# A change to a kernel

A Trainium2 kernel in Tile for eight cores. Each change is traced through the code before it is run; then its result is given, and at the end why.

## The inputs

From the reference program:

~~~python
kernel_name = 'mk_recurrent_d1_jaxref_r4_70e197'
~~~

The reference program's inputs, by name, type and shape, before any split over the cores:

~~~text
L0_attn_input: bfloat16 [8, 1024, 256]
L0_attn_Wq: bfloat16 [256, 256]
L0_attn_Wk: bfloat16 [256, 256]
L0_attn_Wv: bfloat16 [256, 256]
L0_attn_Wo: bfloat16 [256, 256]
L0_attn_bo: bfloat16 [256]
L0_ffn_g1: bfloat16 [256]
L0_ffn_w_qkv: bfloat16 [256, 768]
L0_ffn_w_o: bfloat16 [256, 256]
L0_ffn_g2: bfloat16 [256]
L0_ffn_w_router: bfloat16 [256, 8]
L0_ffn_w1: bfloat16 [8, 256, 512]
L0_ffn_w2: bfloat16 [8, 512, 256]
~~~

## The kernel

This version passes the check below. Parts that the changes do not touch are left out, as marked.

~~~python
import math
import ml_dtypes
import numpy as np
import concourse.bass as bass
import concourse.tile as tile
from concourse import mybir
from concourse.kernels.custom_comms import mesh
BF = mybir.dt.bfloat16
FH = mybir.dt.float16
F32 = mybir.dt.float32
I32 = mybir.dt.int32
AF = mybir.ActivationFunctionType
OP = mybir.AluOpType
AX = mybir.AxisListType
GROUP = [list(range(8))]
T, E, H, D, NT, NE, CAP, SL, WN = 1024, 256, 16, 16, 8, 8, 320, 64, 96
def input_shard_spec():
    return {"L0_attn_input": (("core_a", "core_b", "hbm"), None, None)}
def _tables():
    t = np.arange(T, dtype=np.float64)
    th = 10000.0 ** (-np.arange(0, E, 2, dtype=np.float64) / E)
    al = t[:, None] * th[None]
# ... lines 23 to 26 left out
    c32 = np.concatenate(
        [
# ... lines 29 to 32 left out
            np.tile(np.arange(1, 8, dtype=np.float64)[None], (128, 1)),
# ... lines 34 to 36 left out
            np.tile(1.0 - np.arange(8, dtype=np.float64)[None] * 2.0**-20, (128, 1)),
# ... lines 38 to 42 left out
    c16 = np.concatenate(
        [
# ... lines 45 to 48 left out
            np.tile(np.arange(1, 129, dtype=np.float64)[None], (128, 1)),
            np.tile(-np.arange(1, 129, dtype=np.float64)[None], (128, 1)),
# ... lines 51 to 56 left out
def bc(ap, shape, ax):
    return ap.unsqueeze(ax).to_broadcast(shape)
def newton_rsqrt(nc, wk, v, n, name):
    V = nc.vector
    y = wk.tile([128, n], F32, name="rs_y" + name)
    t = wk.tile([128, n], F32, name="rs_t" + name)
    V.tensor_scalar(t[:].bitcast(I32), v.bitcast(I32), 1, None, OP.logical_shift_right)
    V.tensor_scalar(y[:].bitcast(I32), t[:].bitcast(I32), -1.0, 1597463007.0, OP.mult, OP.add)
    for _ in range(3):
        V.scalar_tensor_tensor(t[:], y[:], -0.5, y[:], OP.mult, OP.mult)
        V.tensor_mul(t[:], t[:], v)
        V.scalar_tensor_tensor(y[:], t[:], 1.5, y[:], OP.add, OP.mult)
    return y
def capacity(tc, nc, moe, wk, psM, jtab, ones, trim1, gsend):
    V, A, G, PE = nc.vector, nc.scalar, nc.gpsimd, nc.tensor
    yield 4.5
    gall = moe.tile([128, 8, NT], F32, name="gall")
    mesh.tile_mesh_alltoall_device(tc, gall[:], gsend[:], replica_groups=GROUP)
    gf = gall[:].rearrange("p r n -> p (r n)")
    lo = moe.tile([128, 1], F32, name="lo")
    V.memset(lo[:], 0.0)
    w = 1.0 / 8.0
    thr = wk.tile([128, 7], F32, name="thr")
    V.tensor_scalar(thr[:], jtab, w, None, OP.mult)
    for it in range(6):
        ge = moe.tile([128, 7, 64], BF, name="ge")
        V.tensor_tensor(ge[:], bc(gf, [128, 7, 64], 1), bc(thr[:], [128, 7, 64], 2), OP.is_ge)
        ct = wk.tile([128, 7], BF, name="ct")
        with nc.allow_low_precision("counts up to 64 are exact"):
            V.reduce_sum(ct[:], ge[:], AX.X)
        pc = psM.tile([128, 7], F32, name="psC", tag="m")
        yield 1.3 if it == 0 else 1.7
        PE.matmul(pc[:], lhsT=ones, rhs=ct[:], start=True, stop=True)
        nxt = wk.tile([128, 7], F32, name="thn")
        V.tensor_scalar(nxt[:], jtab, w / 8.0, lo[:], OP.mult, OP.add)
        jj = wk.tile([128, 7], F32, name="jj")
        js = wk.tile([128, 1], F32, name="js")
        V.tensor_scalar(jj[:], pc[:], float(CAP) - 0.5, 0.0, OP.is_ge, OP.add, accum_out=js[:])
        thr = wk.tile([128, 7], F32, name="thr")
        V.scalar_tensor_tensor(thr[:], js[:].to_broadcast([128, 7]), w, nxt[:], OP.mult, OP.add)
        V.scalar_tensor_tensor(lo[:], js[:], w, lo[:], OP.mult, OP.add)
        w /= 8.0
    hi = wk.tile([128, 1], F32, name="hi")
    V.tensor_scalar(hi[:], lo[:], w * 8.0, None, OP.add)
    gt = moe.tile([128, 64], BF, name="gt")
    ngr = wk.tile([128, 1], F32, name="ngr")
    V.tensor_scalar(gt[:], gf, hi[:], 0.0, OP.is_ge, OP.add, accum_out=ngr[:])
    ngb = wk.tile([128, 1], BF, name="ngb")
    V.tensor_copy(ngb[:], ngr[:])
    eqv = moe.tile([128, 64], BF, name="eqv")
    V.scalar_tensor_tensor(eqv[:], gf, lo[:], gt[:], OP.is_ge, OP.subtract)
    yield 1.2
    pe_ = psM.tile([128, 132], F32, name="psE", tag="m")
# ... lines 110 to 112 left out
    ngt = wk.tile([128, 1], F32, name="ngt")
    V.tensor_scalar(ngt[:], pe_[:, 128:129], -1.0, float(CAP) - 0.5, OP.mult, OP.add)
    ex = moe.tile([128, 64], F32, name="ex")
    V.tensor_copy(ex[:], pe_[:, 64:128])
    cum = moe.tile([128, 64], F32, name="cum")
# ... lines 118 to 121 left out
    gret = moe.tile([128, 8, NT], F32, name="gret")
    V.tensor_mul(gret[:].rearrange("p r n -> p (r n)"), cum[:], gf)
    gsel = moe.tile([128, NE, NT], F32, name="gsel")
    mesh.tile_mesh_alltoall_device(tc, gsel[:], gret[:], replica_groups=GROUP)
    return gsel
def token_ranks(nc, moe, psM, tri, ones, gsel):
    V, A, G, PE = nc.vector, nc.scalar, nc.gpsimd, nc.tensor
    gne = gsel[:].rearrange("p e n -> p n e")
    sel = moe.tile([128, NT, NE], BF, name="sel")
    V.tensor_scalar(sel[:], gne, 0.0, None, OP.is_gt)
    gh = moe.tile([128, NT, NE], FH, name="gh")
    V.tensor_copy(gh[:], gne)
    yield 1.3
    pz = psM.tile([128, NT + 1, NE], F32, name="psZ", tag="m")
# ... lines 136 to 139 left out
def expert_masks(nc, moe, iotas, pidx, tot):
    V, G = nc.vector, nc.gpsimd
    ta = tot[:].rearrange("p (a two) -> p two a", two=2)[:, 0]
    mk = [moe.tile([128, 4, 128], BF, name="mk%d" % z) for z in range(2)]
    hA = moe.tile([128, 4], F32, name="hA")
    V.tensor_scalar(hA[:], ta, pidx, None, OP.is_ge)
    V.tensor_tensor(mk[0][:], bc(iotas[0], [128, 4, 128], 1), bc(ta, [128, 4, 128], 2), OP.is_le)
    G.tensor_scalar(mk[1][:], mk[0][:], -1.0, 1.0, OP.mult, OP.add)
    return mk, hA
def experts(nc, moe, psM, iotas, e16, slot, xf, gh, masks, w1, w2, ohT, ye):
    V, A, G, PE = nc.vector, nc.scalar, nc.gpsimd, nc.tensor
    oh = moe.tile([128, NT, 4, 128], FH, name="oh")
    G.memset(oh[:, :, :, WN:128], 0.0)
    hr = [moe.tile([128, 4, 128], BF, name="hr%d" % z) for z in range(2)]
# ... lines 154 to 156 left out
    for n in range(NT):
        sn = slot[:, n, :].rearrange("p (a two) -> p two a", two=2)
        shape = [128, 4, WN]
        o2 = moe.tile(shape, FH, name="oh2%d" % (n % 2))
# ... lines 161 to 164 left out
    xeT = moe.tile([128, 2, 4, 128], BF, name="xeT")
    pgs = [psM.tile([128, 512], F32, name="psG", tag="m") for c in range(2)]
# ... lines 167 to 174 left out
    pg = psM.tile([128, 4, 2], F32, name="psg", tag="m")
# ... lines 176 to 180 left out
    gp = moe.tile([128, 4, 2], F32, name="gp")
    V.tensor_copy(gp[:], pg[:])
    gs = moe.tile([128, 4], F32, name="gs")
# ... lines 184 to 186 left out
    for p in range(4):
        ps = psM.tile([128, T], FH, name="psOT", tag="m")
# ... lines 189 to 193 left out
    for p in range(4):
        for z in range(2):
            ph = psM.tile([128, 4, WN], F32, name="psH", tag="m")
# ... lines 197 to 202 left out
        py = psM.tile([128, E], F32, name="psYE", tag="m")
# ... lines 204 to 209 left out
def careful(tc, nc, ins, out, c32_d, c16_d, e16_d, rot_d):
    V, A, G, PE = nc.vector, nc.scalar, nc.gpsimd, nc.tensor
    from contextlib import ExitStack
    with ExitStack() as st:
        pool = lambda name, bufs=1, **kw: st.enter_context(tc.tile_pool(name="z" + name, bufs=bufs, **kw))
        per = pool("per")
        wk = pool("wk", 2)
        psM = pool("psM", 3, space=bass.MemoryType.PSUM)
        psS = pool("psS", 2, space=bass.MemoryType.PSUM)
        xs = per.tile([128, NT, E], BF, name="zxs")
        nc.sync.dma_start(out=xs[:], in_=ins["L0_attn_input"][0, :, :].rearrange("(n p) e -> p n e", p=128))
        c32 = per.tile([128, c32_d.shape[1]], F32, name="zc32")
        nc.sync.dma_start(out=c32[:], in_=c32_d[:, :])
        c16 = per.tile([128, c16_d.shape[1]], BF, name="zc16")
        nc.sync.dma_start(out=c16[:], in_=c16_d[:, :])
        e16 = per.tile([128, 128], FH, name="ze16")
        nc.sync.dma_start(out=e16[:], in_=e16_d[:, :])
        gb = {}
        for n in ("L0_attn_bo", "L0_ffn_g1", "L0_ffn_g2"):
            gb[n] = per.tile([128, E], BF, name="z" + n)
# ... lines 230 to 233 left out
        identf = per.tile([128, 128], F32, name="zidf")
        V.tensor_copy(identf[:], ident)
        xn = per.tile([128, NT, E], F32, name="zxn")
        x2 = per.tile([128, NT, E], F32, name="zx2")
        y = per.tile([128, NT, E], F32, name="zy")
        so = per.tile([128, NT, E], F32, name="zso")
        aT = per.tile([128, 2, T], F32, name="zaT")
        xf = per.tile([128, NT, E], FH, name="zxf")
        gsend = per.tile([128, NE, NT], F32, name="zgsend")
        mv = per.tile([128, NT, 2], F32, name="zmv")
        sv = per.tile([128, NT], F32, name="zsv")
        def square_mean(src):
            for n in range(NT):
                sq = wk.tile([128, E], F32, name="zsq")
                V.scalar_tensor_tensor(sq[:], src[:, n, :], 1.0 / E, src[:, n, :], OP.mult, OP.mult, accum_out=sv[:, n : n + 1])
            V.tensor_scalar(sv[:], sv[:], 1e-6, None, OP.add)
            return newton_rsqrt(nc, wk, sv[:], NT, "z")
        def transposed(src, dst):
            for c in range(2):
                for n in range(NT):
                    ps = psM.tile([128, 128], F32, name="zpt", tag="m")
                    PE.matmul(ps[:], lhsT=src[:, n, 128 * c : 128 * c + 128], rhs=identf[:], start=True, stop=True)
                    V.tensor_copy(dst[:, c, 128 * n : 128 * n + 128], ps[:])
        def project(w, width, use):
            for n in range(NT):
                ps = psM.tile([128, width], F32, name="zpp", tag="m")
                for c in range(2):
                    PE.matmul(ps[:], lhsT=aT[:, c, 128 * n : 128 * n + 128], rhs=w[:, c, :], start=c == 0, stop=c == 1)
                use(n, ps)
        def attend(q, k, v):
            for h in range(H):
                hs = slice(D * h, D * h + D)
                qT = wk.tile([D, T], F32, name="zqT")
                kT = wk.tile([D, T], F32, name="zkT")
                for src, dst in ((q, qT), (k, kT)):
                    for b in range(2):
                        ps = psM.tile([D, 512], F32, name="zph", tag="m")
# ... lines 271 to 273 left out
                for n in range(NT):
                    w = 128 * n + 128
                    S = psS.tile([128, T], F32, name="zS", tag="S")
# ... lines 277 to 279 left out
                    sb = wk.tile([128, T], F32, name="zsb")
                    V.tensor_copy(sb[:, 0:w], S[:, 0:w])
                    G.affine_select(sb[:, w - 128 : w], sb[:, w - 128 : w], pattern=[[-1, 128]], compare_op=OP.is_ge, fill=-1.0e30, base=0, channel_multiplier=1)
                    m = wk.tile([128, 2], F32, name="zm")
                    V.reduce_max(m[:, 0:1], sb[:, 0:w], AX.X)
                    V.tensor_scalar(m[:, 0:1], m[:, 0:1], -0.25, None, OP.mult)
                    A.activation(sb[:, 0:w], sb[:, 0:w], AF.Exp, bias=m[:, 0:1], scale=0.25, accum_out=m[:, 1:2])
                    pT = wk.tile([128, NT, 128], F32, name="zpT")
                    for b in range(0, n + 1, 4):
                        e = min(n + 1, b + 4)
                        ps = psM.tile([128, 4, 128], F32, name="zpP", tag="m")
# ... lines 291 to 293 left out
                    acc = psM.tile([128, D], F32, name="zac", tag="m")
                    for j in range(n + 1):
                        PE.matmul(acc[:], lhsT=pT[:, j, :], rhs=v[:, j, hs], start=j == 0, stop=j == n)
                    V.reciprocal(m[:, 1:2], m[:, 1:2])
                    V.tensor_scalar(y[:, n, hs], acc[:], m[:, 1:2], None, OP.mult)
        for n in range(NT):
            bst = wk.tile([128, 6], F32, name="zbst")
# ... lines 301 to 306 left out
        with tc.tile_pool(name="zatt", bufs=1) as ap:
            q, k, v, hn = (ap.tile([128, NT, E], F32, name="zatt%d" % i) for i in range(4))
            wt = ap.tile([128, 2, E], F32, name="zwt")
            wb = ap.tile([128, 2, 3 * E], BF, name="zwb")
            rot = ap.tile([128, rot_d.shape[1]], BF, name="zrot")
            nc.sync.dma_start(out=rot[:], in_=rot_d[:, :])
            cosL, sinL = (rot[:, 1024 * i : 1024 * i + 1024].rearrange("p (n f) -> p n f", n=NT) for i in range(2))
            def o_weight(name):
                nc.sync.dma_start(out=wb[:, :, 0:E], in_=ins[name][:, :].rearrange("(c p) e -> p c e", p=128))
                ps = psM.tile([128, 2, E], BF, name="zpw", tag="m")
                for ic in range(2):
                    for oc in range(2):
                        PE.transpose(ps[:, ic, 128 * oc : 128 * oc + 128], wb[:, oc, 128 * ic : 128 * ic + 128], ident)
                V.tensor_copy(wt[:], ps[:])
            def rotate(dst, src, pairs, cs, sn, n):
                a, b = (src[:, n, :].rearrange("p (g f two) -> p two g f", f=pairs, two=2)[:, i] for i in range(2))
                da, db = (dst[:, n, :].rearrange("p (g f two) -> p two g f", f=pairs, two=2)[:, i] for i in range(2))
                shape = [128, E // 2 // pairs, pairs]
                c, z = bc(cs[:, n, :], shape, 1), bc(sn[:, n, :], shape, 1)
                t = [wk.tile(shape, F32, name="zr%d%d" % (pairs, i)) for i in range(4)]
                V.tensor_mul(t[0][:], a, c)
                V.tensor_mul(t[1][:], b, z)
                V.tensor_mul(t[2][:], b, c)
                V.tensor_mul(t[3][:], a, z)
                V.tensor_sub(da, t[0][:], t[1][:])
                V.tensor_add(db, t[2][:], t[3][:])
# ... lines 333 to 368 left out
            def gate(n, ps):
                m = wk.tile([128, 2], F32, name="zm")
                V.reduce_max(m[:, 0:1], ps[:], AX.X)
                pr = wk.tile([128, NE], F32, name="zpr")
                V.tensor_scalar(pr[:], ps[:], m[:, 0:1], None, OP.subtract)
                A.activation(pr[:], pr[:], AF.Exp, accum_out=m[:, 1:2])
                pt = wk.tile([128, NE], F32, name="zptt")
                V.tensor_mul(pt[:], pr[:], tie)
                m8 = wk.tile([128, NE], F32, name="zm8")
                V.max(m8[:], pt[:])
                V.reciprocal(m[:, 1:2], m[:, 1:2])
                V.tensor_scalar(pr[:], pr[:], m[:, 1:2], None, OP.mult)
                V.scalar_tensor_tensor(gsend[:, :, n], pt[:], m8[:, 1:2], pr[:], OP.is_ge, OP.mult)
            project(wt[:, :, 0:NE], NE, gate)
        def run(steps):
            while True:
                try:
                    next(steps)
                except StopIteration as e:
                    return e.value
        moe = pool("moe")
        w1 = moe.tile([128, NE, 2, 512], BF, name="zw1")
        w2 = moe.tile([128, NE, 4, E], BF, name="zw2")
# ... lines 392 to 396 left out
        rank = moe.tile([128, NT, NE], F32, name="zrank")
        V.tensor_copy(rank[:], pz[:, 0:NT, :])
        tot = moe.tile([128, NE], F32, name="ztot")
        V.memset(tot[:], float(SL))
        masks = expert_masks(nc, moe, iotas, pidx, tot)
        ohT = moe.tile([128, 4, T], FH, name="zohT")
        ye = moe.tile([128, 4, E], FH, name="zye")
        for rnd in range(CAP // SL):
            now = moe.tile([128, NT, NE], F32, name="znow")
            V.tensor_scalar(now[:], rank[:], 1.0 - SL * rnd, None, OP.add)
            ok = moe.tile([128, NT, NE], F32, name="zok")
            V.scalar_tensor_tensor(ok[:], now[:], 0.5, sel[:], OP.is_ge, OP.mult)
            V.scalar_tensor_tensor(ok[:], now[:], SL + 0.5, ok[:], OP.is_le, OP.mult)
            slot = moe.tile([128, NT, NE], BF, name="zslot")
# ... lines 411 to 414 left out
            for n in range(NT):
                ps = psM.tile([128, E], F32, name="zps2", tag="m")
# ... lines 417 to 419 left out
        for n0 in range(0, NT, 2):
            ob = moe.tile([128, 2, E], BF, name="zob")
            for n in range(n0, n0 + 2):
                th = wk.tile([128, E], F32, name="zth")
# ... lines 424 to 427 left out
            rv = moe.tile([128, 8, 2 * E], BF, name="zrv")
# ... lines 429 to 431 left out
def kernel(tc, ins, outs):
    nc = tc.nc
    out = outs[0]
    V, A, G, PE = nc.vector, nc.scalar, nc.gpsimd, nc.tensor
# ... lines 436 to 439 left out
    with ExitStack() as whole, ExitStack() as st:
        flp = whole.enter_context(tc.tile_pool(name="flp", bufs=1))
        pool = lambda name, bufs=1, **kw: st.enter_context(tc.tile_pool(name=name, bufs=bufs, **kw))
        per = pool("per")
        flag = flp.tile([1, 1], I32, name="flag")
        ppool = pool("pp", 6)
        wk = pool("wk", 2)
# ... lines 447 to 450 left out
        xs = per.tile([128, NT, E], BF, name="xs")
        xin = ins["L0_attn_input"][0, :, :].rearrange("(n p) e -> p n e", p=128)
        ffn_cm = tc.tile_pool(name="ffn", bufs=1, side="right")
        ffn = ffn_cm.__enter__()
        pre_cm = tc.tile_pool(name="pre", bufs=1)
        pre = pre_cm.__enter__()
        wp2_cm = tc.tile_pool(name="wp2", bufs=2)
        wp2 = wp2_cm.__enter__()
        g1cb = per.tile([128, 2], BF, name="g1cb")
        with nc.allow_non_contiguous_dma("512 bytes"):
            G.dma_start(out=g1cb[:], in_=ins["L0_ffn_g1"][:].rearrange("(c p) -> p c", p=128))
        c16 = per.tile([128, c16_np.shape[1]], BF, name="c16t")
        wqkv = pre.tile([128, 2, 3 * E], BF, name="wqkv")
# ... lines 464 to 467 left out
        c32 = per.tile([128, c32_np.shape[1]], F32, name="c32t")
        nc.sync.dma_start(out=c32[:], in_=c32_d[:, :])
        nc.sync.dma_start(out=xs[:, 4:8, :], in_=xin[:, 4:8, :])
        rot = pre.tile([128, rot_np.shape[1]], BF, name="rott")
        e16 = per.tile([128, 128], FH, name="e16t")
        nc.sync.dma_start(out=e16[:], in_=e16_d[:, :])
        wraw = {}
        for n in ("q", "k", "v", "o"):
            w = pre.tile([128, 2, E], BF, name="wraw" + n)
# ... lines 477 to 479 left out
        wof = per.tile([128, 2, E], BF, name="wof")
        nc.sync.dma_start(out=wof[:], in_=ins["L0_ffn_w_o"][:, :].rearrange("(c p) e -> p c e", p=128))
        wr = per.tile([128, 2, NE], BF, name="wr")
        nc.sync.dma_start(out=wr[:], in_=ins["L0_ffn_w_router"][:, :].rearrange("(c p) e -> p c e", p=128))
        g2b = per.tile([128, E], BF, name="g2b")
        nc.sync.dma_start(out=g2b[:], in_=ins["L0_ffn_g2"][:].partition_broadcast(128))
        g2cb = per.tile([128, 2], BF, name="g2cb")
        with nc.allow_non_contiguous_dma("512 bytes"):
            nc.sync.dma_start(out=g2cb[:], in_=ins["L0_ffn_g2"][:].rearrange("(c p) -> p c", p=128))
        bob = per.tile([128, E], BF, name="bob")
# ... lines 490 to 508 left out
        g1c = per.tile([128, 2], F32, name="g1c")
        V.tensor_copy(g1c[:], g1cb[:])
        g2c = per.tile([128, 2], F32, name="g2c")
        def rsqrt(v, n, name):
            return newton_rsqrt(nc, wk, v, n, name)
        mv = per.tile([128, NT, 2], F32, name="mv")
        lnr, nmr = [], []
        def stats(hf):
            for n in range(4 * hf, 4 * hf + 4):
                stt = wk.tile([128, 6], F32, name="bst")
# ... lines 519 to 521 left out
            ve = wk.tile([128, 8], F32, name="ve")
# ... lines 523 to 525 left out
            m = per.tile([128, 4], F32, name="nmr%d" % hf)
# ... lines 527 to 529 left out
        xn = ffn.tile([128, NT, E], F32, name="xn")
        xnb = pre.tile([128, 4, 2, 128], BF, name="xnb")
        rx = pre.tile([128, 4, 2, 128], BF, name="rx")
        l0T = pre.tile([128, 4, 512], BF, name="l0T")
        wT = {}
        for n in ("q", "k"):
            wT[n] = pre.tile([128, 2, H, 32], BF, name="wT" + n)
        wT["v"] = pre.tile([128, 2, E], BF, name="wTv")
        wT["o"] = per.tile([128, 2, E], BF, name="wTo")
        def l0_weights():
# ... lines 540 to 542 left out
            for n in ("q", "k", "v", "o"):
                ps = psM.tile([128, 2, E], BF, name="psWT", tag="m")
# ... lines 545 to 555 left out
        def normalised(hf):
            for j in range(4):
                n = 4 * hf + j
                G.tensor_scalar(xn[:, n, :], xs[:, n, :], lnr[hf][:, j : j + 1], nmr[hf][:, j : j + 1], OP.mult, OP.add)
        def l0_rope(hf):
# ... lines 561 to 566 left out
            ta = wp2.tile([128, 4, 128], BF, name="ropa")
            tb = wp2.tile([128, 4, 128], BF, name="ropb")
# ... lines 569 to 571 left out
            ta2 = wp2.tile([128, 4, 128], BF, name="ropa")
            tb2 = wp2.tile([128, 4, 128], BF, name="ropb")
# ... lines 574 to 577 left out
        kT = per.tile([128, 4, T], BF, name="kT")
        VL = per.tile([128, NT, H, 17], BF, name="VL")
        VF = ffn.tile([128, NT, H, 17], FH, name="VF")
        G.memset(VL[:, :, :, 16:17], 1.0)
        G.memset(VF[:, :, :, 16:17], 1.0)
        def check(rs, part):
            rc = wk.tile([128] + list(rs.shape[1:]), F32, name="rc%d" % part)
            V.tensor_scalar(rc[:], rs, 2.0**-100, 2.0**100, OP.max, OP.min)
            V.scalar_tensor_tensor(rc[:], rc[:], 1.0, rs, OP.mult, OP.is_equal, accum_out=good[:, part : part + 1])
        def l0_pre(hf):
            for n in range(4 * hf, 4 * hf + 4):
                ps = psM.tile([128, 4, 128], BF, name="psT", tag="m")
# ... lines 590 to 594 left out
            qz = qzp.tile([128, H, 512], BF, name="qzL", tag="qz")
            qzL.append(qz)
            for g in range(4):
                for w in ("k", "q"):
                    ps = psM.tile([128, 512], F32, name="psP", tag="m")
# ... lines 600 to 603 left out
                    else:
                        qt_ = wp2.tile([128, 512], BF, name="qtmp")
# ... lines 606 to 608 left out
            for n in range(4 * hf, 4 * hf + 4):
                ps = psM.tile([128, E], F32, name="psV", tag="m")
# ... lines 611 to 613 left out
        kTF = ffn.tile([128, 8, T], BF, name="kTF")
        zero = per.tile([128, 8], BF, name="zero")
        V.memset(zero[:], 0.0)
        qkn = [pre.tile([128, 2, H, 64], BF, name="qkn%d" % i) for i in range(2)]
# ... lines 618 to 620 left out
        for i in range(2):
            z = qzp.tile([128, H, 512], BF, name="qzF", tag="qz")
# ... lines 623 to 630 left out
        kap = per.tile([128, H], F32, name="kap")
        wp = pre.tile([128, 2, 3 * E], F32, name="wp")
        whl = pre.tile([128, 2, 2, 3 * E], BF, name="whl")
        g1s = pre.tile([128, 2, 128], BF, name="g1s")
        def ffn_scales():
            for c in range(2):
                V.tensor_scalar(g1s[:, c, :], ones, g1c[:, c : c + 1], 1.0 / E, OP.mult, OP.mult)
        def ffn_weights():
            pcm = psS.tile([128, 2, 512], F32, name="psCM", tag="S")
            for cs in (slice(0, 512), slice(512, 768)):
                ps = pcm[:, cs.start // 512, 0 : cs.stop - cs.start]
                for c in range(2):
                    PE.matmul(ps, lhsT=g1s[:, c, :], rhs=wqkv[:, c, cs], start=c == 0, stop=c == 1)
                for c in range(2):
                    V.scalar_tensor_tensor(wp[:, c, cs], wqkv[:, c, cs], g1c[:, c : c + 1], ps, OP.mult, OP.subtract)
                    A.copy(whl[:, 0, c, cs], wp[:, c, cs])
                    V.tensor_sub(whl[:, 1, c, cs], wp[:, c, cs], whl[:, 0, c, cs])
        xTf = [pre.tile([128, 2, 128], BF, name="xTf%d" % i) for i in range(4)]
        def ffn_a(n):
            ps = psM.tile([128, 2, 128], BF, name="psT", tag="m")
            for c in range(2):
                PE.transpose(ps[:, c, :], xs[:, n, 128 * c : 128 * c + 128], ident)
            (A.copy if n < 4 else V.tensor_copy)(xTf[n % 4][:], ps[:])
        def ffn_b(n):
# ... lines 655 to 657 left out
            if n < 4:
                both = psS.tile([128, 2, 512], F32, name="S", tag="S")
                ps, pv = both[:, 0, :], both[:, 1, 0:256]
            else:
                ps = psM.tile([128, 512], F32, name="psQK", tag="m")[:]
            for i in range(4):
                PE.matmul(ps, lhsT=xT_[:, i % 2, :], rhs=whl[:, i // 2, i % 2, 0:512], start=i == 0, stop=i == 3)
            if n >= 4:
                pv = psM.tile([128, 256], F32, name="psVF", tag="m")[:]
# ... lines 667 to 669 left out
            r = wp2.tile([128, 32, 2, 8], F32, name="rq1")
            r1 = r[:].rearrange("p h two f -> p two h f")
            r2 = wp2.tile([128, 2, 32, 8], F32, name="rq2")
# ... lines 673 to 691 left out
            l1 = wk.tile([128, 32], F32, name="l1")
            V.tensor_reduce(l1[:, 0:nl], rf[:, 0:nl], AX.X, OP.add, apply_absolute_value=True)
            if n == 0:
                kb = wk.tile([128, H], BF, name="kapb")
                V.tensor_copy(kb[:], l1[:, 16:32])
                ps2 = psM.tile([128, H], F32, name="psk", tag="m")
# ... lines 698 to 700 left out
        def ffn_c(n):
# ... lines 702 to 704 left out
            for half in range(2):
                ps = psM.tile([128, 8, 128], BF, name="psQ", tag="m")
# ... lines 707 to 713 left out
        def ffn_pre(n0, n1):
            for n in range(n0, n1):
                ffn_a(n)
            for n in range(n0, n1):
                ffn_b(n)
                if n > n0:
                    ffn_c(n - 1)
            ffn_c(n1 - 1)
        def ops_l0(h, qc):
            return qzL[qc][:, h, :], kT[:, h // 4, :]
        def ops_ffn(h, qc):
            return qzF[qc][:, h % 2, h // 2, :], kTF[:, h // 2, :]
        yF = ffn.tile([128, NT, E], FH, name="yF")
        rsF = ffn.tile([128, NT, H], F32, name="rsF")
        good = per.tile([128, 10], F32, name="good")
        def blocks(t0, nq):
            if nq == 1:
                own = [(t0 - 1, 0, 0), (t0, 0, 128)] if t0 % 2 else [(t0, 0, 0)]
                return [own] + [[(kb, 0, 0), (kb + 1, 0, 128)] for kb in range(0, t0 // 2 * 2, 2)]
            tiles = [[(kb, 0, 0)] for kb in range(t0 + 1)] + [[(t0 + 1, 128, 0)]]
            if nq == 4:
                tiles.append([(t0 + 2, 256, 0), (t0 + 3, 384, 256)])
            return tiles
        def attn(ops, Vt, y, segments, raw, direct=None):
# ... lines 738 to 743 left out
            def emit_s(t0, nq, un, pr, kb, first, last_):
                hp, qw, qoff = 8 // max(nq, 2), 128 * nq, 128 * (t0 % 4)
                S = psS.tile([128, hp, 128 * max(nq, 2)], F32, name="S", tag="S")
                for b, q0, off in kb:
                    for s in range(hp):
                        qa, ka = ops(4 * un + hp * pr + s, t0 // 4)
                        PE.matmul(S[:, s, off : off + qw - q0], lhsT=ka[:, 128 * b : 128 * b + 128], rhs=qa[:, qoff + q0 : qoff + qw], start=True, stop=True)
                return S, kb[-1][2] + qw - kb[-1][1]
            accs = {}
            def weighted(tile_, P):
                t0, nq, un, pr, kb, first, last_ = tile_
                hp = 8 // max(nq, 2)
                if first:
                    accs[un] = psA.tile([128, nq, 4, 17], F32, name="acc", tag="acc")
                acc = accs[un]
                for b, q0, off in kb:
                    for s in range(hp):
                        for qt in reversed(range(q0 // 128, nq)):
                            PE.matmul(
                                acc[:, qt, hp * pr + s, :],
                                lhsT=P[:, s, off + 128 * qt - q0 : off + 128 * qt - q0 + 128],
                                rhs=Vt[:, b, 4 * un + hp * pr + s, :],
                                start=(first and b == kb[0][0] and s == 0 and qt == nq - 1),
                                stop=(b == t0 + qt if nq > 1 else last_ and b == kb[-1][0]),
                                skip_group_check=True,
                            )
                if last_:
                    if nq == 1 and un == 3:
                        direct(t0, acc)
                    elif raw:
                        A.copy(rawL[:, t0 : t0 + nq, 4 * un : 4 * un + 4, :], acc[:])
                    else:
                        rs = rsF[:, t0 : t0 + nq, 4 * un : 4 * un + 4]
                        V.reciprocal(rs, acc[:, :, :, 16])
                        V.tensor_mul(y[:, t0 : t0 + nq, 64 * un : 64 * un + 64].rearrange("p n (h d) -> p n h d", d=D), acc[:, :, :, 0:16], rs.unsqueeze(3).to_broadcast([128, nq, 4, D]))
            ahead = [emit_s(*tiles[0]), emit_s(*tiles[1])]
            late = None
            for i, tile_ in enumerate(tiles):
                t0, nq, un, pr, kb = tile_[0:5]
                hp, qw = 8 // max(nq, 2), 128 * max(nq, 2)
                S, w = ahead.pop(0)
                P = ppool.tile([128, hp, qw], BF, name="P", tag="P")
                A.activation(P[:, :, 0:w], S[:, :, 0:w], AF.Exp, scale=0.25)
                early = nq == 1
                if late is not None and early:
                    weighted(*late)
                if i + 2 < len(tiles):
                    ahead.append(emit_s(*tiles[i + 2]))
                if kb[-1][0] >= t0:
                    nb = len(kb) if nq > 1 else qw // 128
                    diag = P[:].rearrange("p s (b c) -> p s b c", b=nb)[:, :, :, 0:128]
                    if t0 >= 6:
                        d0 = kb[-1][2] // 128 if nq == 1 else 0
                        V.tensor_mul(diag[:, :, d0], diag[:, :, d0], bc(keep, [128, hp, 128], 1))
                    else:
                        G.affine_select(diag, diag, pattern=[[0, hp], [0, nb], [1, 128]], compare_op=OP.is_ge, fill=0.0, base=0, channel_multiplier=-1)
                if not raw:
                    weighted(tile_, P)
                else:
                    if late is not None and not early:
                        weighted(*late)
                    late = (tile_, P)
                yield hp * w * 0.000833 + 0.055
            if late is not None:
                weighted(*late)
        xnT = ffn.tile([128, 2, T], FH, name="xnT")
        gsend = per.tile([128, NE, NT], F32, name="gsend")
        def xn_transposed(hf):
            xh = wp2.tile([128, 4, E], FH, name="xh")
            G.tensor_copy(xh[:], xn[:, 4 * hf : 4 * hf + 4, :])
            for c in range(2):
                ps = psM.tile([128, 512], FH, name="psXT", tag="m")
                for j in range(4):
                    PE.transpose(ps[:, 128 * j : 128 * j + 128], xh[:, j, 128 * c : 128 * c + 128], e16[:])
                V.tensor_copy(xnT[:, c, 512 * hf : 512 * hf + 512], ps[:])
        def router(qc):
            sl = slice(4 * qc, 4 * qc + 4)
            ts = slice(512 * qc, 512 * qc + 512)
            yT = mid.tile([128, 2, 512], FH, name="yTF")
            yield 1.2
            for c in range(2):
                ps = psM.tile([128, 512], FH, name="psY", tag="m")
                for j in range(4):
                    PE.transpose(ps[:, 128 * j : 128 * j + 128], yF[:, 4 * qc + j, 128 * c : 128 * c + 128], e16[:])
                V.tensor_copy(yT[:, c, :], ps[:])
            yield 0.7
            xgT = mid.tile([128, 2, 512], FH, name="xgT")
            for co in range(2):
                ps = psM.tile([128, 512], F32, name="psX2T", tag="m")
                for c in range(2):
                    PE.matmul(ps[:], lhsT=wof[:, c, 128 * co : 128 * co + 128], rhs=yT[:, c, :], start=c == 0, stop=c == 1)
                t = mid.tile([128, 512], F32, name="x2T%d" % co)
                V.tensor_add(t[:], ps[:], xnT[:, co, ts])
                A.mul(xgT[:, co, :], t[:], g2c[:, co : co + 1])
                yield 0.3
            ss = wk.tile([128, 4], F32, name="ss")
            for hf in range(2):
                ps = psM.tile([128, 2, E], F32, name="psX2", tag="m")
                for z in range(2):
                    for c in range(2):
                        PE.matmul(ps[:, z, :], lhsT=yT[:, c, 256 * hf + 128 * z : 256 * hf + 128 * z + 128], rhs=wof[:, c, :], start=c == 0, stop=c == 1)
                yield 0.4
                n0 = 4 * qc + 2 * hf
                V.tensor_add(x2[:, n0 : n0 + 2, :], ps[:], xn[:, n0 : n0 + 2, :])
                for z in range(2):
                    sq = mid.tile([128, E], F32, name="sq%d" % z)
                    V.scalar_tensor_tensor(sq[:], x2[:, n0 + z, :], 1.0 / E, x2[:, n0 + z, :], OP.mult, OP.mult, accum_out=ss[:, 2 * hf + z : 2 * hf + z + 1])
            yield 0.6
            pl = psM.tile([128, 4, NE], F32, name="psL", tag="m")
            for j in range(4):
                for c in range(2):
                    PE.matmul(pl[:, j, :], lhsT=xgT[:, c, 128 * j : 128 * j + 128], rhs=wr[:, c, :], start=c == 0, stop=c == 1)
            V.tensor_scalar(ss[:], ss[:], 1e-6, None, OP.add)
            rr = rsqrt(ss[:], 4, "c")
            lg = wk.tile([128, 4, NE], F32, name="lg")
            V.scalar_tensor_tensor(lg[:], pl[:], 16.0, bc(rr[:], [128, 4, NE], 2), OP.mult, OP.mult)
            mx = wk.tile([128, 4], F32, name="mx")
            V.reduce_max(mx[:], lg[:], AX.X)
            pr = wk.tile([128, 4, NE], F32, name="pr")
            V.tensor_sub(pr[:], lg[:], bc(mx[:], [128, 4, NE], 2))
            A.activation(pr[:], pr[:], AF.Exp)
            pt = wk.tile([128, 4, NE], F32, name="pt")
            V.tensor_mul(pt[:], pr[:], bc(tie, [128, 4, NE], 1))
            m8 = wk.tile([128, 4, NE], F32, name="m8")
            for j in range(4):
                V.max(m8[:, j, :], pt[:, j, :])
            sm = wk.tile([128, 4], F32, name="sm")
            V.reduce_sum(sm[:], pr[:], AX.X)
            V.reciprocal(sm[:], sm[:])
            V.tensor_mul(pr[:], pr[:], bc(sm[:], [128, 4, NE], 2))
            V.tensor_tensor(pt[:], pt[:], bc(m8[:, :, 1], [128, 4, NE], 2), OP.is_ge)
            V.tensor_mul(gsend[:, :, sl].rearrange("p e n -> p n e"), pr[:], pt[:])
            for j in range(4):
                n = 4 * qc + j
                V.scalar_tensor_tensor(xf[:, n, :], x2[:, n, :], rr[:, j : j + 1], g2b[:], OP.mult, OP.mult)
        ffn_scales()
        stats(0)
        ffn_weights()
        ffn_pre(0, 4)
        stats(1)
        ffn_pre(4, 8)
        for _ in attn(ops_ffn, VF, yF, [(0, 4, range(4)), (4, 4, range(4))], False):
            pass
        normalised(0)
        normalised(1)
        l0_weights()
        xn_transposed(0)
        xn_transposed(1)
        l0_rope(0)
        l0_pre(0)
        l0_rope(1)
        l0_pre(1)
        check(rsF[:].rearrange("p n h -> p (n h)"), 0)
        wp2_cm.__exit__(None, None, None)
        pre_cm.__exit__(None, None, None)
        mid = pool("mid", 1, reuse_waits="tile")
        rawL = mid.tile([128, NT, H, 17], F32, name="rawL")
        x2 = mid.tile([128, NT, E], F32, name="x2")
        xf = mid.tile([128, NT, E], FH, name="xf")
        for _ in router(0):
            pass
        ffn_cm.__exit__(None, None, None)
        moe = pool("moe", 1, reuse_waits="tile")
        w1 = qzp.tile([128, NE, 2, 512], BF, name="w1", tag="qz")
        w2 = moe.tile([128, NE, 4, E], BF, name="w2")
        for e in range(NE):
            nc.sync.dma_start(out=w1[:, e], in_=ins["L0_ffn_w1"][e, :, :].rearrange("(c p) f -> p c f", p=128))
            nc.sync.dma_start(out=w2[:, e], in_=ins["L0_ffn_w2"][e, :, :].rearrange("(c p) f -> p c f", p=128))
        u = moe.tile([128, NT, E], BF, name="u")
        so = moe.tile([128, 6, E], BF, name="so")
        yL = mid.tile([128, 4, E], BF, name="yL", tag="yTF")
        yTL = mid.tile([128, 2, 512], BF, name="yTL", tag="xgT")
        def normalise(t0, nt, j0, h0, h1, eng, part):
            rs = wk.tile([128, 4, H], F32, name="rsL")
            rv = rs[:, 0:nt, h0:h1]
            V.reciprocal(rv, rawL[:, t0 : t0 + nt, h0:h1, 16])
            check(rv, part)
            for j in range(nt):
                eng.tensor_tensor(yL[:, j0 + j, D * h0 : D * h1].rearrange("p (h d) -> p h d", d=D), rawL[:, t0 + j, h0:h1, 0:16], bc(rs[:, j, h0:h1], [128, h1 - h0, D], 2), OP.mult)
        def y_transposed(c, j0, nt, ps):
            for j in range(nt):
                PE.transpose(ps[:, 128 * j : 128 * j + 128], yL[:, j0 + j, 128 * c : 128 * c + 128], ident)
            V.tensor_copy(yTL[:, c, 128 * j0 : 128 * (j0 + nt)], ps[:, 0 : 128 * nt])
        def project(t0, nt, eng, part):
            normalise(t0, nt, 0, 0, H, eng, part)
            yield 1.5
            for c in range(2):
                y_transposed(c, 0, nt, psM.tile([128, 512], BF, name="psYL", tag="m")[:])
            yield 0.8
            for hf in range(nt // 2):
                po = psM.tile([128, 2, E], F32, name="psO", tag="m")
                for z in range(2):
                    for c in range(2):
                        PE.matmul(po[:, z, :], lhsT=yTL[:, c, 256 * hf + 128 * z : 256 * hf + 128 * z + 128], rhs=wT["o"][:, c, :], start=c == 0, stop=c == 1)
                V.tensor_add(so[:, t0 + 2 * hf : t0 + 2 * hf + 2, :], po[:], bc(bob[:], [128, 2, E], 1))
        def send(n0, nt, ob, queues):
            w = ob.shape[1]
            if n0 < 4:
                rv = moe.tile([128, 8 * w], BF, name="rv%d" % n0)[:]
            else:
                rv = tail_[:, 2048 * (n0 - 4) : 2048 * (n0 - 4) + 8 * w]
            rv = rv.rearrange("p (r f) -> p r f", r=8)
            mesh.tile_mesh_allgather_device(tc, rv, ob[:], "R p f -> S p R f", replica_groups=GROUP, stream=n0)
            for n in range(nt):
                for i, q in enumerate(queues):
                    r = slice(i * 8 // len(queues), (i + 1) * 8 // len(queues))
                    q.dma_start(out=out[r, 128 * (n0 + n) : 128 * (n0 + n) + 128, :].rearrange("r p e -> p r e"), in_=rv[:, r, E * n : E * n + E])
            return rv
        def all_good(allg):
            gl = wk.tile([128, 1], BF, name="gl")
            V.tensor_scalar(gl[:], allg[:], 267.5, None, OP.is_ge)
            ps = psM.tile([1, 2], F32, name="psFl", tag="m")
            PE.matmul(ps[:], lhsT=gl[:], rhs=ones[:, 0:2], start=True, stop=True)
            fo = wk.tile([1, 2], BF, name="fo")
            V.tensor_copy(fo[:], ps[:])
            fi = wk.tile([1, 8, 2], BF, name="fi")
            mesh.tile_mesh_allgather_device(tc, fi[:], fo[:], "R p f -> S p R f", replica_groups=GROUP, stream=9)
            s1 = wk.tile([1, 8], F32, name="s1")
            s2 = wk.tile([1, 1], F32, name="s2")
            V.tensor_scalar(s1[:], fi[:, :, 0], 127.5, 0.0, OP.is_ge, OP.add, accum_out=s2[:])
            V.tensor_scalar(flag[:], s2[:], 7.5, None, OP.is_lt)
        def final(n0):
            ob = moe.tile([128, 2 * E], BF, name="ob%d" % (n0 // 2 % 2))
            ob2 = ob[:].rearrange("p (n e) -> p n e", n=2)
            t = moe.tile([128, 2, E], BF, name="fin")
            V.tensor_mul(t[:], so[:, n0 : n0 + 2, :], u[:, n0 : n0 + 2, :])
            V.tensor_add(ob2, t[:], xs[:, n0 : n0 + 2, :])
            send(n0, 2, ob, [nc.sync])
        vv = moe.tile([128, 2, E], F32, name="vv")
        tail_ = qzp.tile([128, 4 * 2048], BF, name="tail", tag="qz")
        def residual():
            for j in range(2):
                G.tensor_mul(vv[:, j, :], u[:, 6 + j, :], bob[:])
                G.tensor_add(vv[:, j, :], vv[:, j, :], xs[:, 6 + j, :])
        def last(t, acc):
            j = t - 6
            rs = wk.tile([128, 4], F32, name="rs%d" % j)
            V.reciprocal(rs[:], acc[:, 0, :, 16])
            V.tensor_mul(yL[:, 2 + j, 192:256].rearrange("p (h d) -> p h d", d=D), acc[:, 0, :, 0:16], bc(rs[:], [128, 4, D], 2))
            check(rs[:], (4, 8)[j])
            if j:
                allg = wk.tile([128, 1], F32, name="allg")
                V.reduce_sum(allg[:], good[:], AX.X)
            yield
            while "residual" not in done:
                next(other)
            po = psM.tile([128, E], F32, name="psO", tag="m")
            PE.matmul(po[:], lhsT=yTL[:, 0, 256 + 128 * j : 384 + 128 * j], rhs=wT["o"][:, 0, :], start=True, stop=False, skip_group_check=True)
            y_transposed(1, 2 + j, 1, psM.tile([128, 512], BF, name="psYL", tag="m")[:])
            yield
            PE.matmul(po[:], lhsT=yTL[:, 1, 256 + 128 * j : 384 + 128 * j], rhs=wT["o"][:, 1, :], start=False, stop=True, skip_group_check=True)
            if j:
                all_good(allg)
            ob = moe.tile([128, E], BF, name="obl%d" % j)
            t = moe.tile([128, E], F32, name="fn%d" % j)
            V.tensor_mul(t[:], po[:], u[:, 6 + j, :])
            V.tensor_add(ob[:, 0:E], t[:], vv[:, j, :])
            if j:
                rv = tail_[:, 6144 : 8192].rearrange("p (r f) -> p r f", r=8)
                for z in range(2):
                    hp = slice(64 * z, 64 * z + 64)
                    mesh.tile_mesh_allgather_device(tc, rv[hp], ob[hp, :], "R p f -> S p R f", replica_groups=GROUP, stream=7 + z)
                    nc.sync.dma_start(out=out[:, 896 + 64 * z : 960 + 64 * z, :].rearrange("r p e -> p r e"), in_=rv[hp, :, 0:E])
            else:
                send(6 + j, 1, ob, [nc.scalar])
        lasts = {}
        def direct(t, acc):
            lasts[t] = last(t, acc)
            next(lasts[t])
        done = set()
        def gates():
            gsel = yield from capacity(tc, nc, moe, wk, psM, jtab, ones, trim1, gsend)
            while "attended" not in done:
                yield 0.3
            yield from project(0, 4, G, 1)
            done.add("projected")
            pz, sel, gh = yield from token_ranks(nc, moe, psM, tri, ones, gsel)
            slot = moe.tile([128, NT, NE], BF, name="slot")
            par = lambda t, z: t.rearrange("p n (a two) -> p two n a", two=2)[:, z]
            V.scalar_tensor_tensor(par(slot[:], 1), par(pz[:, 0:NT, :], 1), -128.0, par(sel[:], 1), OP.add, OP.mult)
            V.scalar_tensor_tensor(par(slot[:], 0), par(pz[:, 0:NT, :], 0), 1.0, par(sel[:], 0), OP.add, OP.mult)
            tot = moe.tile([128, NE], F32, name="tot")
            V.tensor_copy(tot[:], pz[:, NT, :])
            def masks():
                ps2 = moe.tile([128, 4], F32, name="ps2")
                t2 = tot[:].rearrange("p (a two) -> p two a", two=2)
                V.tensor_add(ps2[:], t2[:, 0], t2[:, 1])
                V.tensor_scalar(ps2[:], ps2[:], 128.5, 0.0, OP.is_le, OP.add, accum_out=good[:, 5:6])
                tw = moe.tile([128, NE], F32, name="tw")
                V.tensor_scalar(tw[:], tot[:], WN + 0.5, 0.0, OP.is_le, OP.add, accum_out=good[:, 7:8])
                return expert_masks(nc, moe, iotas, pidx, tot)
            yield from experts(nc, moe, psM, iotas, e16, slot, xf, gh, masks, w1, w2, ohT_, ye_)
        def scatter(ns):
            ohT, ye = ohT_, ye_
            for n in ns:
                ps = psM.tile([128, E], F32, name="psS2", tag="m")
                yield 0.6
                for p in range(4):
                    PE.matmul(ps[:], lhsT=ohT[:, p, 128 * n : 128 * n + 128], rhs=ye[:, p, :], start=p == 0, stop=p == 3)
                z_ = x2[:, n, :]
                V.tensor_add(z_, z_, ps[:])
                th = moe.tile([128, E], F32, name="th%d" % (n % 2))
                A.activation(th[:], z_, AF.Tanh, scale=0.5)
                V.scalar_tensor_tensor(u[:, n, :], th[:], 1.0, z_, OP.add, OP.mult)
        ye_ = moe.tile([128, 4, E], FH, name="ye")
        ohT_ = moe.tile([128, 4, T], FH, name="ohT")
        def chain():
            yield from router(1)
            yield from gates()
            yield from scatter(range(0, 2))
            final(0)
            yield from scatter(range(2, 4))
            final(2)
            while "half" not in done:
                yield 0.3
            yield from scatter(range(4, 6))
            final(4)
            yield from scatter(range(6, 8))
            residual()
            done.add("residual")
        def attention():
            half = project(4, 2, V, 2)
            n0, n1 = 24, 24 + 24
            for k, cost in enumerate(attn(ops_l0, VL, None, [(0, 4, range(4)), (4, 2, range(4)), (6, 2, range(2)), (6, 1, [2, 3]), (7, 1, [2, 3])], True, direct)):
                yield cost
                if k == n0:
                    done.add("attended")
                if k == n1 - 1:
                    while "projected" not in done:
                        next(other)
                if k in (n1, n1 + 4, n1 + 6) and next(half, None) is None:
                    done.add("half")
                if k == n1 + 2 * 8 + 2:
                    normalise(6, 2, 2, 0, 8, V, 3)
                if k == n1 + 2 * 8 + 5:
                    y_transposed(0, 2, 2, psM.tile([128, 512], BF, name="psYL", tag="m")[:])
                if k == n1 + 20:
                    normalise(6, 1, 2, 8, 12, V, 6)
                if k == n1 + 28:
                    normalise(7, 1, 3, 8, 12, V, 9)
                if k in (n1 + 24, n1 + 25):
                    next(lasts[6], None)
            for _ in lasts[7]:
                pass
        with tc.manual_schedule(engines={mybir.EngineType.PE}):
            other, clock, due = chain(), 0.0, 0.0
            for cost in attention():
                clock += cost
                while other is not None and due <= clock:
                    step = next(other, None)
                    if step is None:
                        other = None
                    else:
                        due = max(due, clock - 1.0) + step
        fv = nc.values_load(flag[0:1, 0:1], min_val=0, max_val=1)
        st.close()
        with tc.If(fv != 0):
            careful(tc, nc, ins, out, c32_d, c16_d, e16_d, rot_d)
~~~

## The check

Each version is built for the chip and then run in the instruction-level simulator with its race detector on. The run must end, and the outputs must be finite and agree with the reference within bounds. A version can fail by a data race, a semaphore race, a deadlock, NaN or inf, wrong values, a read of memory that it has not written, or a refusal by the build. The simulator fills memory that was never written with NaN and refuses most reads of bytes that still belong to an earlier tile. Tile gives a tile its slot at its first write; tiles of one tag take their slots in the order in which the code first writes them, while other ready work may be reordered; a deadlock over slots is found when the kernel is built. The race detector takes semaphore waits and drains, with what follows from them, as order. Queue order serves between TensorE's matmuls and transposes, except in the row-tile case below; on another engine it does not order a compute instruction's write after an earlier compute instruction's read, whatever the distance. It also counts as data races, when nothing orders them, two engines on one PSUM bank and 32-partition quadrant, reads included; two matmuls from different row tiles of one tiling mode into one bank and quadrant; and two Pool instructions in which different Q7 cores both read or both write the same 16 partitions, the cores being counted from each operand's start partition. A wait on an engine's compute instruction covers its earlier compute instructions. Most reads of SBUF or PSUM bytes last written under another tensor's name are refused, padding included.

## Change 1, to the kernel above

~~~diff
--- before.py
+++ after.py
@@ -949,9 +949,9 @@
                     r = slice(i * 8 // len(queues), (i + 1) * 8 // len(queues))
                     q.dma_start(out=out[r, 128 * (n0 + n) : 128 * (n0 + n) + 128, :].rearrange("r p e -> p r e"), in_=rv[:, r, E * n : E * n + E])
             return rv
-        def all_good(allg):
+        def all_good():
             gl = wk.tile([128, 1], BF, name="gl")
-            V.tensor_scalar(gl[:], allg[:], 267.5, None, OP.is_ge)
+            V.tensor_scalar(gl[:], good[:, 9 : 10], allg[:], 267.5, OP.add, OP.is_ge)
             ps = psM.tile([1, 2], F32, name="psFl", tag="m")
             PE.matmul(ps[:], lhsT=gl[:], rhs=ones[:, 0:2], start=True, stop=True)
             fo = wk.tile([1, 2], BF, name="fo")
@@ -975,15 +975,15 @@
             for j in range(2):
                 G.tensor_mul(vv[:, j, :], u[:, 6 + j, :], bob[:])
                 G.tensor_add(vv[:, j, :], vv[:, j, :], xs[:, 6 + j, :])
+        allg = moe.tile([128, 1], F32, name="allg")
         def last(t, acc):
             j = t - 6
+            if j:
+                V.reduce_sum(allg[:], good[:, 0:9], AX.X)
             rs = wk.tile([128, 4], F32, name="rs%d" % j)
             V.reciprocal(rs[:], acc[:, 0, :, 16])
             V.tensor_mul(yL[:, 2 + j, 192:256].rearrange("p (h d) -> p h d", d=D), acc[:, 0, :, 0:16], bc(rs[:], [128, 4, D], 2))
-            check(rs[:], (4, 8)[j])
-            if j:
-                allg = wk.tile([128, 1], F32, name="allg")
-                V.reduce_sum(allg[:], good[:], AX.X)
+            check(acc[:, 0, :, 16], (4, 9)[j])
             yield
             while "residual" not in done:
                 next(other)
@@ -993,7 +993,7 @@
             yield
             PE.matmul(po[:], lhsT=yTL[:, 1, 256 + 128 * j : 384 + 128 * j], rhs=wT["o"][:, 1, :], start=False, stop=True, skip_group_check=True)
             if j:
-                all_good(allg)
+                all_good()
             ob = moe.tile([128, E], BF, name="obl%d" % j)
             t = moe.tile([128, E], F32, name="fn%d" % j)
             V.tensor_mul(t[:], po[:], u[:, 6 + j, :])
@@ -1080,7 +1080,7 @@
                 if k == n1 + 20:
                     normalise(6, 1, 2, 8, 12, V, 6)
                 if k == n1 + 28:
-                    normalise(7, 1, 3, 8, 12, V, 9)
+                    normalise(7, 1, 3, 8, 12, V, 8)
                 if k in (n1 + 24, n1 + 25):
                     next(lasts[6], None)
             for _ in lasts[7]:
~~~

### Trace

1. Hunks in order.
   - `all_good()` loses its parameter. `gl` becomes `good[:, 9 : 10]` plus pointer scalar `allg[:]`, compared with 267.5. It touches `good` column 9, `allg` and `gl` (wk).
   - `allg = moe.tile([128, 1], F32, name="allg")` is new in the moe pool. The wk tile of that name goes.
   - In `last`, the reduction moves to the top for j = 1 and covers `good[:, 0:9]`.
   - The check in `last` reads `acc[:, 0, :, 16]` (PSUM) instead of `rs[:]`, into column 4 or 9 (before, 4 or 8).
   - The call becomes `all_good()`.
   - `normalise(7, 1, 3, 8, 12, V, 9)` becomes part 8. Tags `rc8` and `rc9` swap users.

2. Names. `last` no longer assigns `allg`, so it is a free variable of `kernel`, as it is in `all_good`. The assignment stands before `def last`. `all_good` is defined earlier but first called from `last(7)`, after the assignment ran. No unbound name arises.

3. Columns of `good`, by writer: 0 from `check(rsF...)`; 1 from `project(0, 4, G, 1)`; 2 from `project(4, 2, V, 2)`; 3 from `normalise(6, 2, 2, 0, 8, V, 3)`; 4 from `last(6)`; 5 and 7 from `masks`; 6 from `normalise(6, 1, ...)`; 8 from `normalise(7, ...)`; 9 from `last(7)`. Ten columns, each with one writer. The reduction therefore needs 0 to 8 written earlier in the code; otherwise it would read NaN.

4. Does column 8 come before the reduction? Tile counts of `attn(ops_l0, ...)`, whose segment expansion is partly left out, follow from `blocks` and are confirmed by the constants.
   - (0,4): 3 block lists, hp = 2, so 2 pairs, 4 units: 24, which is `n0`.
   - (4,2): 6 lists, hp = 4, 4 units: 24, so n1 = 48.
   - (6,2): 8 lists, 2 units: k = 48..63.
   - (6,1): 1 own + 3 = 4 lists, units 2 and 3: k = 64..67 and 68..71.
   - (7,1): 4 lists, units 2 and 3: k = 72..75 and 76..79.

   With `raw` true and nq = 1, each tile is weighted one trip late by `weighted(*late)`. Unit 2 of t = 7 ends with tile 75, weighted in trip 76, where its `A.copy(rawL...)` is written. Trip 76 is n1 + 28, so `normalise(7, 1, 3, 8, 12, V, 8)` follows that copy. Tile 79 is weighted after the loop by the closing `if late is not None:`, and that calls `direct(7)`. Column 8 precedes the reduction by three trips.

5. Columns 5 and 7: is `masks` emitted before `direct(7)`? The wait `while "residual" not in done` in `last(7)` stands after its first `yield`, hence after the reduction, so it cannot serve. But `direct(6)` runs in trip 72 (tile 71 late), and `if k in (n1 + 24, n1 + 25): next(lasts[6], None)` resumes `last(6)` in the same trip. That resume gets past `while "residual" not in done` only with residual done, which is after `yield from gates()` and so after `experts`, to which `masks` is passed. Its call inside `experts` is left out; that call is unchanged, and the expert masks are needed there. Columns 5 and 7 are written by trip 72.

6. Remaining columns. Column 4 is written in `last(6)` before its first yield, trip 72. Column 6 comes at trip 68, after tile 67's late copy in that trip. Column 3 is at trip 66. Column 2 comes at `next(half, None)` in trip 48. Column 1 is forced by the `"projected"` loop at k = 47. Column 0 precedes the loop. All of 0..8 are under the name `good` when `reduce_sum` is traced, so Tile records a dependency on each writer, whatever V order the scheduler picks.

7. Is column 9 read before it is written? `check(acc[:, 0, :, 16], (4, 9)[j])` is traced before the first yield of `last(7)`, and `all_good()` is called after the second. The tensor_scalar gets a RAW dependency on the accumulator write and another on `allg`. The Trainium skill warns that the DVE drain does not make a same-engine read-after-write safe, particularly for a [P,1] statistic used as the next op's scalar; here both are recorded dependencies that Tile turns into semaphore waits. The read of columns 0:9 and the write of column 9 are disjoint bytes, so no WAR arises.

8. Does the count still reach 268? 128 (rsF, 8 x 16) + 64 + 32 + 16 + 4 + 4 + 4 + 8 + 4 = 264 in columns 0..8, plus 4 in column 9. 264 + 4 >= 267.5 holds. Small integers are exact in fp32. No term is counted twice, since the sum stops at column 8.

9. Testing the sum instead of its reciprocal: `check` clamps to 2^-100..2^100 and tests equality with the source. The range is symmetric under reciprocal, and an ordinary softmax denominator lies inside it. Infinity clamps and fails the equality, as intended. The flag stays 0 for normal data, so `careful` is not taken.

10. Operand rules for the new PSUM reads. The tensor_scalar has one PSUM input with SBUF output. The scalar_tensor_tensor takes `rc` in SBUF and `acc` in PSUM; the Trainium skill's PSUM page permits at most one PSUM tensor input to a VectorE instruction, and this has exactly one. Shapes: `acc[:, 0, :, 16]` is [128, 4], `rc` is [128, 4]. Pointer then immediate in the new tensor_scalar is the form `g1s` already uses (`g1c[:, c : c + 1], 1.0 / E`). All start at partition 0, so quadrants agree.

11. Bank conflict or slot cycle? The check holds `acc` a little longer on V. For `last(6)` its slot's next writer is a PE matmul of a later unit, which Tile makes wait for every accessor; `last(7)` has no later unit. The two V instructions need only `acc`, `rc` and `good`, nothing from a later PE instruction, so no cycle closes. The bank is held by that one tile, so no other tile's matmul meets the reads there.

12. Space: moe gains one 4-byte-per-partition tile with padding, while wk (bufs 2) loses the tag. `allg` is written once and never rewritten, so bufs = 1 cannot block. `rc8` and `rc9` keep 16 bytes each.

13. Weighing: nothing found breaks order, contents or legality. The riskiest new access is `V.reduce_sum(allg[:], good[:, 0:9], AX.X)` reaching column 8, closed by `if k == n1 + 28: normalise(7, 1, 3, 8, 12, V, 8)` at trip 76, before `direct(7)` after the loop. A pass is forecast.

Verdict before the run: it passes the check (chance of passing: 92 in 100).

### Result

The version passed the check.

## Why change 1 passed

A near version read memory that it had not written, or went out of bounds:

~~~text
concourse.bass_interp.WorkerFailure: Worker process crashed during simulation: 1 (exit code 1), 2 (exit code 1), 3 (exit code 1), 4 (exit code 1), 5 (exit code 1), 6 (exit code 1), 7 (exit code 1), 8 (exit code 1)
Worker 1 raised RuntimeError: Attempt to read data for sbuf tensor good_204 (id: 53) accessed memory that's partially uninitialized
(The other workers' errors are in this exception's `raised`, and on stderr.)
~~~

From that version to this one:

~~~diff
--- before.py
+++ after.py
@@ -979,10 +979,10 @@
         def last(t, acc):
             j = t - 6
+            if j:
+                V.reduce_sum(allg[:], good[:, 0:9], AX.X)
             rs = wk.tile([128, 4], F32, name="rs%d" % j)
             V.reciprocal(rs[:], acc[:, 0, :, 16])
             V.tensor_mul(yL[:, 2 + j, 192:256].rearrange("p (h d) -> p h d", d=D), acc[:, 0, :, 0:16], bc(rs[:], [128, 4, D], 2))
             check(acc[:, 0, :, 16], (4, 9)[j])
-            if not j:
-                V.reduce_sum(allg[:], good[:, 0:9], AX.X)
             yield
             while "residual" not in done:
~~~

The change could most easily have broken at `V.reduce_sum(allg[:], good[:, 0:9], AX.X)`, which needs nine columns written first.

In the near version the reduction stood after the checks under `if not j:`, so it ran in `last(6)`. All eight of its workers crashed, and the one error printed, worker 1's, is "Attempt to read data for sbuf tensor good_204 (id: 53) accessed memory that's partially uninitialized". `last(6)` makes its first step when tile 71 is weighted, in trip k = 72. Column 8 is written by `normalise(7, 1, 3, 8, 12, V, 8)` at `k == n1 + 28`, which is 76. So column 8 at least was unwritten. The message does not name the column.

Here `if j:` puts the reduction in `last(7)`, begun by the closing `weighted(*late)` after trip 79. By then trip 76 has written column 8, and the resume of `last(6)` at trip 72 has found `"residual"` done, hence columns 5 and 7. Column 9 is added later by `good[:, 9 : 10]` in `all_good()`.

The deciding rule comes from the check and the message: bytes must be written before they are read. Tile orders recorded accesses; it cannot supply a missing earlier write.

On a chip. No chip run of this version is shown, and a pass in the simulator leaves that open.

The trace in hindsight. Steps 4 and 5 decided it: column 8 at trip 76, and `"residual"` done by trip 72, both before `direct(7)`. The recount agrees: 24 + 24 + 16 + 8 + 8 = 80 trips, and 264 + 4 = 268 against 267.5. Step 3 named NaN as what an unwritten column would give, where the near version's read was stopped with an error.

Step 4 leaned on the segment expansion left out of `attn`, cross-checked by `n0` and `n1`. Step 5 took the call of `masks` inside `experts`, which is not printed. The pass settles, for the simulator, that all nine columns are written before the sum, that the check may read `acc` in PSUM, and that the build takes a pointer scalar followed by an immediate.

To carry over. When a reduction over a buffer of partial results moves between the resumable steps of a generator, list the writer of every column and the loop trip at which each is emitted, and compare them with the trip of the read.
